# A change to a kernel

A Trainium2 kernel in Tile. Each change is traced through the code before it is run; then its result is given, and at the end why.

## The inputs

From the reference program:

~~~python
kernel_name = 'mk_decoder_postln_d1_seqx_r8_1fca56'
~~~

The reference program's inputs, by name, type and shape:

~~~text
x: float32 [32, 64, 512]
ctx_4096: float32 [32, 64, 512]
L0_attn_freqs_cos: float32 [1, 64]
L0_attn_freqs_sin: float32 [1, 64]
L0_attn_wq: float32 [4096, 512]
L0_attn_wk: float32 [1024, 512]
L0_attn_wv: float32 [1024, 512]
L0_attn_wo: float32 [512, 4096]
L0_attn_k_cache: float32 [128, 32, 8, 128]
L0_attn_v_cache: float32 [128, 32, 8, 128]
L0_attn_block_idx: int32 [16]
L0_xattn_Wq: float32 [512, 4096]
L0_xattn_bq: float32 [4096]
L0_xattn_Wkv: float32 [512, 2048]
L0_xattn_bkv: float32 [2048]
L0_xattn_Wo: float32 [4096, 512]
L0_xattn_bo: float32 [512]
L0_ffn_W: float32 [512, 512]
L0_ffn_b: float32 [512]
L0_ffn_A: float32 [8, 512, 16]
L0_ffn_B: float32 [8, 16, 512]
L0_ffn_p_scores: float32 [8]
~~~

## The kernel

This version passes the check below. Parts that the changes do not touch are left out, as marked.

~~~python
import math
from contextlib import ExitStack
import concourse.bass as bass
import concourse.tile as tile
from concourse import mybir
from concourse.masks import make_identity
from concourse._compat import with_exitstack
F32 = mybir.dt.float32
I32 = mybir.dt.int32
AF = mybir.ActivationFunctionType
ALU = mybir.AluOpType
AX = mybir.AxisListType
PSUM = bass.MemoryType.PSUM
P = 128
DIM = 512
NH, NKV, HD = 32, 8, 128
REP = NH // NKV
NT = 2048
SEQ = 64
TB = 512
NTB = NT // TB
TPB = TB // P
NC = DIM // P
BLOCK, NBLK, TOPK = 32, 128, 16
NSEL = BLOCK * TOPK
NKEY = NSEL + SEQ
NKC = (NKEY + P - 1) // P
HALF = NKEY // 2
SQ = 32
NQD = P // SQ
NBK = NKEY // SQ
MOVES = (
# ... lines 33 to 35 left out
SHARED, NPC = 4, 9
NE, RANK = 8, 16
LN_EPS = 1e-5
NORM_EPS = 1e-6
CLAMP = 0.5
SCALE = 1.0 / math.sqrt(HD)
# ... lines 42 to 72 left out
):
    nc = tc.nc
    const = ctx.enter_context(tc.tile_pool(name="const", bufs=1))
    act = ctx.enter_context(tc.tile_pool(name="act", bufs=1))
    small = ctx.enter_context(tc.tile_pool(name="small", bufs=4))
    big = ctx.enter_context(tc.tile_pool(name="big", bufs=1))
    dram = ctx.enter_context(tc.tile_pool(name="dram", bufs=1, space=bass.MemoryType.DRAM))
    ident = const.tile([P, P], F32, name="ident")
    make_identity(nc, ident)
    bk = const.tile([P, NKV], F32, name="bk")
    bv = const.tile([P, NKV], F32, name="bv")
    acc = [act.tile([P, TPB, DIM], F32, tag=f"acc{b}", name=f"acc{b}") for b in range(NTB)]
    xT = []
    def token_room(b, name):
        return act.tile([P, NC, TB], F32, tag=f"xT{b % 2}", name=name)
    def load_features(dst, src, tb, queue=nc.sync):
        queue.dma_start(
            out=dst, in_=src[:, tb * TB : (tb + 1) * TB].rearrange("(c p) n -> p c n", p=P)
        )
    def rows(src, tb):
        return src[tb * TB : (tb + 1) * TB, :].rearrange("(j p) f -> p j f", p=P)
    psum = []
    special = {}
    def bank(shape, name, tag=None):
        if tag in special:
            v = special[tag]
            return v.rearrange("p (a b) -> p a b", a=shape[1])
        return psum[-1].tile(shape, F32, tag=tag or "ps", name=name)
    def transpose_rows(src, dst, j, name, tag=None, eng=None):
        pt = bank([P, NC, P], name, tag)
        for c in range(NC):
            nc.tensor.transpose(pt[:, c, :], src[:, c * P : (c + 1) * P], ident)
        eng = eng or (nc.vector.tensor_copy if j % 2 else nc.scalar.copy)
        eng(dst[:, :, j * P : (j + 1) * P], pt)
    def transpose_block(tb, name):
        for j in range(TPB):
            transpose_rows(acc[tb][:, j, :], xT[tb], j, f"{name}_{tb}_{j}")
    def layernorm(tb, name):
        for part in layernorm_parts(tb, name):
            part()
    def layernorm_parts(tb, name, by_act=False):
        a = acc[tb]
        rstd = small.tile([P, TPB], F32, tag="rstd", name=f"rstd_{name}_{tb}")
        mv = small.tile([P, TPB, 2], F32, tag="mv", name=f"mv_{name}_{tb}")
        def stats():
            for j in range(TPB):
                st = small.tile([P, 6], F32, tag="st", name=f"st_{name}_{tb}_{j}")
                nc.vector.bn_stats(st, a[:, j, :])
                nc.vector.bn_aggr(mv[:, j, :], st)
            nc.vector.tensor_scalar_add(rstd, mv[:, :, 1], LN_EPS)
            nc.scalar.activation(rstd, rstd, AF.Sqrt)
        def scale():
            nc.vector.reciprocal(rstd, rstd)
            for j in range(TPB):
                nc.vector.tensor_scalar(
                    a[:, j, :], a[:, j, :], mv[:, j, 0:1], rstd[:, j : j + 1],
                    ALU.subtract, ALU.mult,
                )
        def scale_by_act():
            nc.vector.reciprocal(rstd, rstd)
            shift = small.tile([P, TPB], F32, tag="shift", name=f"shift_{name}_{tb}")
            nc.vector.scalar_tensor_tensor(shift, mv[:, :, 0], -1.0, rstd, ALU.mult, ALU.mult)
            for j in range(TPB):
                nc.scalar.activation(
                    a[:, j, :], a[:, j, :], AF.Identity, bias=shift[:, j : j + 1],
                    scale=rstd[:, j : j + 1],
                )
        return stats, scale_by_act if by_act else scale
    def layernorm_tile(tb, j, name):
        a = acc[tb][:, j, :]
        st = small.tile([P, 6], F32, tag="st", name=f"st_{name}_{tb}_{j}")
        nc.vector.bn_stats(st, a)
        mv = small.tile([P, 2], F32, tag="mv1", name=f"mv_{name}_{tb}_{j}")
        nc.vector.bn_aggr(mv, st)
        rstd = small.tile([P, 1], F32, tag="rstd1", name=f"rstd_{name}_{tb}_{j}")
        nc.vector.tensor_scalar_add(rstd, mv[:, 1:2], LN_EPS)
        nc.scalar.activation(rstd, rstd, AF.Sqrt)
        nc.vector.reciprocal(rstd, rstd)
        nc.vector.tensor_scalar(a, a, mv[:, 0:1], rstd, ALU.subtract, ALU.mult)
    HF = DIM // 2
    def quarter(i, j):
        return slice(2 * i, 2 * i + 2), slice(j * HF, (j + 1) * HF)
    def left_sums(eng, a11, a12, a21, a22, s):
        eng.tensor_tensor(s[3], a11, a21, ALU.subtract)
        eng.tensor_tensor(s[1], a21, a22, ALU.add)
        eng.tensor_tensor(s[2], s[1], a11, ALU.subtract)
        eng.tensor_tensor(s[4], a12, s[2], ALU.subtract)
    def right_sums(eng, b11, b12, b21, b22, t):
        eng.tensor_tensor(t[3], b22, b12, ALU.subtract)
        eng.tensor_tensor(t[1], b12, b11, ALU.subtract)
        eng.tensor_tensor(t[2], b22, t[1], ALU.subtract)
        eng.tensor_tensor(t[4], b21, t[2], ALU.subtract)
    def load_quarter(dst, src, i, j, queue=nc.sync):
        r = slice(i * HF, (i + 1) * HF)
        queue.dma_start(
            out=dst, in_=src[r, j * HF : (j + 1) * HF].rearrange("(c p) n -> p c n", p=P)
        )
    def operands(pre, name):
        return {i: big.tile([P, 2, HF], F32, tag=f"{pre}{i}", name=f"{name}_{i}")
                for i in range(1, 8)}
    def load_left(src, name, eng):
        w = operands("wq", name)
        s21 = w[5]
        for dst, (k, m) in ((w[1], (0, 0)), (w[2], (1, 0)), (w[4], (1, 1)), (s21, (0, 1))):
            load_quarter(dst, src, k, m)
        left_sums(eng, w[1], w[2], s21, w[4], {1: w[5], 2: w[6], 3: w[7], 4: w[3]})
        return w
    def load_right(src, name, eng, queue=nc.sync, first=None):
        w = first or load_right_first(src, name, queue)
        for i in range(3, 8):
            w[i] = big.tile([P, 2, HF], F32, tag=f"wo{i}", name=f"{name}_{i}")
        b12 = w[5]
        for dst, (k, n) in ((w[3], (1, 1)), (b12, (0, 1))):
            load_quarter(dst, src, k, n, queue)
        right_sums(eng, w[1], b12, w[2], w[3], {1: w[5], 2: w[6], 3: w[7], 4: w[4]})
        return w
    def load_right_first(src, name, queue=nc.sync):
        w = {i: big.tile([P, 2, HF], F32, tag=f"wo{i}", name=f"{name}_{i}") for i in (1, 2)}
        for i in (1, 2):
            load_quarter(w[i], src, i - 1, 0, queue)
        return w
    def token_sums(src, name, eng, pool=big, tag="tx"):
        b = {(i, j): src[:, quarter(i, j)[0], quarter(i, j)[1]]
             for i in range(2) for j in range(2)}
        t = {i: pool.tile([P, 2, HF], F32, tag=f"{tag}{i}", name=f"{name}_{i}")
             for i in range(1, 5)}
        right_sums(eng, b[0, 0], b[0, 1], b[1, 0], b[1, 1], t)
        return {1: b[0, 0], 2: b[1, 0], 3: b[1, 1], 4: t[4], 5: t[1], 6: t[2], 7: t[3]}
    def output_tiles(name):
        return [big.tile([P, 2, TB], F32, tag=f"oT{j}", name=f"{name}_{j}") for j in range(2)]
    def output_sums(o, name):
        a = {(i, j): o[j][:, :, i * HF : (i + 1) * HF] for i in range(2) for j in range(2)}
        t = {i: big.tile([P, 2, HF], F32, tag=f"so{i}", name=f"{name}_{i}") for i in range(1, 5)}
        sub = ALU.subtract
        nc.gpsimd.tensor_tensor(t[1], a[1, 0], a[1, 1], ALU.add)
        nc.gpsimd.tensor_tensor(t[2], t[1], a[0, 0], sub)
        nc.gpsimd.tensor_tensor(t[3], a[0, 0], a[1, 0], sub)
        nc.gpsimd.tensor_tensor(t[4], a[0, 1], t[2], sub)
        return {1: a[0, 0], 2: a[0, 1], 3: t[4], 4: a[1, 1], 5: t[1], 6: t[2], 7: t[3]}
    class Product:
        def __init__(self, left, right, name, tags):
            self.left, self.right, self.name, self.tags = left, right, name, tags
            self.banks = {}
            self.reads = []
        def read(self):
            while self.reads:
                self.reads.pop(0)()
        def mul(self, b, i, first=False):
            if first:
                self.banks[b] = bank([P, 2, HF], f"{self.name}{b}", self.tags[b])
            for m in range(2):
                for k in range(2):
                    nc.tensor.matmul(
                        self.banks[b][:, m, :], self.left[i][:, k, m * P : (m + 1) * P],
                        self.right[i][:, k, :], start=(first and m + k == 0),
                        stop=(m + k == 2), skip_group_check=True,
                    )
            return self.banks[b]
    class Queries(Product):
        def __init__(self, left, right, qT, name, tags, bias=None):
            super().__init__(left, right, name, tags)
            self.c = {(i, j): qT[:, quarter(i, j)[0], quarter(i, j)[1]]
                      for i in range(2) for j in range(2)}
            self.bias = bias
            self.early = False
        def final(self, y, i, j):
            c = self.c[i, j]
            if self.bias is None:
                nc.vector.tensor_tensor(c, y, c, ALU.add)
                return
            for m in range(2):
                nc.vector.scalar_tensor_tensor(
                    c[:, m, :], y[:, m, :], self.bias[2 * i + m], c[:, m, :], ALU.add, ALU.add
                )
        def step(self, i):
            c = self.c
            assert not self.reads
            if i == 1:
                nc.scalar.copy(c[1, 0], self.mul("x", 1, True))
            elif i == 2:
                x = self.mul("x", 2)
                if self.bias is None:
                    nc.scalar.copy(c[0, 0], x)
                else:
                    for m in range(2):
                        nc.scalar.activation(
                            c[0, 0][:, m, :], x[:, m, :], AF.Identity, bias=self.bias[m]
                        )
            elif i == 6:
                y = self.mul("y", 6, True)
                self.reads.append(lambda: nc.vector.tensor_tensor(c[0, 1], y, c[1, 0], ALU.add))
            elif i == 7:
                y = self.mul("y", 7)
                k = c[1, 1] if self.early else c[1, 0]
                self.reads.append(lambda: nc.vector.tensor_tensor(c[1, 1], y, k, ALU.add))
            elif i == 4:
                y = self.mul("y", 4)
                self.reads.append(lambda: self.final(y, 1, 0))
            elif i == 5 and self.early:
                z = self.mul("z", 5, True)
                self.reads.append(lambda: nc.vector.tensor_tensor(c[1, 1], z, c[1, 0], ALU.add))
            elif i == 5:
                z = self.mul("z", 5, True)
                self.corner = lambda: self.final(z, 1, 1)
            elif i == 3:
                z = self.mul("z", 3)
                self.reads.append(lambda: self.final(z, 0, 1))
    class Projection(Product):
        def __init__(self, left, right, tb, name, tags):
            super().__init__(left, right, name, tags)
            self.acc = acc[tb]
            self.c = {(i, j): acc[tb][:, quarter(i, j)[0], quarter(i, j)[1]]
                      for i in range(2) for j in range(2)}
        def add(self, y, i, j):
            c = self.c[i, j]
            self.reads.append(lambda: nc.vector.tensor_tensor(c, y, c, ALU.add))
        def step(self, i):
            assert not self.reads
            if i == 1:
                x = self.mul("x", 1, True)
                self.add(x, 0, 1)
                rest = self.acc[:, 2:, :].rearrange("p m (k n) -> p m k n", k=2)
                self.reads.append(lambda: nc.vector.tensor_tensor(
                    rest, x[:, :, None, :].to_broadcast([P, 2, 2, HF]), rest, ALU.add
                ))
            elif i == 2:
                self.add(self.mul("x", 2), 0, 0)
            elif i == 6:
                self.add(self.mul("y", 6, True), 0, 1)
            elif i == 7:
                self.add(self.mul("y", 7), 1, 1)
            elif i == 4:
                self.add(self.mul("y", 4), 1, 0)
            elif i == 5:
                self.add(self.mul("z", 5, True), 1, 1)
            elif i == 3:
                self.add(self.mul("z", 3), 0, 1)
    class KeysValues(Product):
        def __init__(self, left, right, c, bias, name, tags):
            super().__init__(left, right, name, tags)
            self.c, self.bias = c, bias
        def mul(self, b, i, first=False):
            if first:
                self.banks[b] = bank([P, 2, HF], f"{self.name}{b}", self.tags[b])
            o, w, t = self.banks[b], self.left[i], self.right[i]
            for k in range(2):
                nc.tensor.matmul(
                    o[:, 0, :], w[:, k, :HD], t[:, k, :], start=(first and k == 0),
                    stop=False, skip_group_check=True,
                )
            for m in range(2):
                for k in range(2):
                    nc.tensor.matmul(
                        o[:, 1, m * HD : (m + 1) * HD], t[:, k, m * P : (m + 1) * P],
                        w[:, k, HD:], start=False, stop=(m + k == 2), skip_group_check=True,
                    )
            return o
        def copy(self, dst, src, i):
            nc.scalar.activation(dst[:, 0, :], src[:, 0, :], AF.Identity, bias=self.bias[i])
            nc.scalar.copy(dst[:, 1, :], src[:, 1, :])
        def add(self, dst, a, b):
            self.reads.append(lambda: nc.vector.tensor_tensor(dst, a, b, ALU.add))
        def step(self, i):
            c = self.c
            assert not self.reads
            if i == 1:
                x = self.mul("x", 1, True)
                self.copy(c[0, 1], x, 0)
                self.copy(c[1, 0], x, 1)
            elif i == 2:
                self.copy(c[0, 0], self.mul("x", 2), 0)
            elif i == 6:
                y = self.mul("y", 6, True)
                self.add(c[0, 1], y, c[0, 1])
            elif i == 5:
                self.z = self.mul("z", 5, True)
            elif i == 7:
                y = self.mul("y", 7)
                self.add(c[1, 1], y, c[1, 0])
                self.add(c[1, 1], self.z, c[1, 1])
            elif i == 4:
                y = self.mul("y", 4)
                self.add(c[1, 0], y, c[1, 0])
            elif i == 3:
                z = self.mul("z", 3)
                self.add(c[0, 1], z, c[0, 1])
    kv_all = [[dram.tile([P, 2, 2, HF], F32, name=f"kv{g}_{tb}") for tb in range(NTB)]
              for g in range(NKV)]
    KV_ORDER = (1, 6, 5, 7, 2, 4, 3)
    def load_kv_left(gp, pre):
        w = operands(pre, f"xwkv{gp}")
        s21 = w[5]
        for dst, (k, m) in ((w[1], (0, 0)), (w[2], (1, 0)), (w[4], (1, 1)), (s21, (0, 1))):
            for i in range(2):
                c0 = (i * NKV + 2 * gp + m) * HD
                nc.sync.dma_start(
                    out=dst[:, :, i * HD : (i + 1) * HD],
                    in_=xwkv[k * HF : (k + 1) * HF, c0 : c0 + HD].rearrange(
                        "(c p) n -> p c n", p=P
                    ),
                )
        left_sums(nc.gpsimd, w[1], w[2], s21, w[4], {1: w[5], 2: w[6], 3: w[7], 4: w[3]})
        return w
    def keys_values(gp, tb, tiles, tags):
        c = {(i, j): tiles[i][:, j, :, :] for i in range(2) for j in range(2)}
        bias = [bk[:, 2 * gp + i : 2 * gp + i + 1] for i in range(2)]
        return KeysValues(kvw[gp], encR[tb], c, bias, f"kv{gp}_{tb}", tags)
    def store_kv(gp, tb, tiles):
        for i in range(2):
            nc.sync.dma_start(out=kv_all[2 * gp + i][tb], in_=tiles[i])
    kvw, encT, encR = {}, {}, {}
    later = []
    with ExitStack() as ph:
        kv = ph.enter_context(tc.tile_pool(name="kv", bufs=2))
        kc = ph.enter_context(tc.tile_pool(name="kc", bufs=1))
        psum.append(ph.enter_context(tc.tile_pool(name="sps", bufs=1, space=PSUM)))
        sc = ph.enter_context(tc.tile_pool(name="sc", bufs=2, space=PSUM))
        sb = ph.enter_context(tc.tile_pool(name="sa", bufs=2))
        begin = ExitStack()
        begin.enter_context(tc.manual_schedule(engines={
            mybir.EngineType.PE, mybir.EngineType.DVE, mybir.EngineType.Pool,
            mybir.EngineType.Activation, mybir.EngineType.SP,
        }))
        NKT = NSEL // P
        blk = kc.tile([P, NKT], I32, name="blk")
        nc.sync.dma_start(out=blk, in_=block_idx)
        xTs = {0: token_room(0, "xT0")}
        wq0 = operands("wq", "wq0")
        q = {(i, j): xTs[0][:, quarter(i, j)[0], quarter(i, j)[1]]
             for i in range(2) for j in range(2)}
        for i, j, n, (k, m) in ((0, 0, 1, (0, 0)), (1, 0, 2, (1, 0)), (0, 1, 5, (0, 1)), (1, 1, 4, (1, 1))):
            load_quarter(q[i, j], xT_in, i, j, (nc.sync, nc.scalar)[i and j])
            load_quarter(wq0[n], wqT[:, : REP * HD], k, m, (nc.scalar, nc.sync)[n == 5])
        cs = kc.tile([P, HD // 2], F32, name="cs")
        sn = kc.tile([P, HD // 2], F32, name="sn")
        for dst, src in ((cs, cos), (sn, sin)):
            nc.sync.dma_start(out=dst, in_=src.partition_broadcast(P))
        off_i = kc.tile([P, 1], I32, name="off_i")
        for i in range(P // BLOCK):
            nc.gpsimd.iota(
                off_i[i * BLOCK : (i + 1) * BLOCK, :], pattern=[[0, 1]], base=0,
                channel_multiplier=1,
            )
        off = kc.tile([P, 1], F32, name="off")
        nc.vector.tensor_copy(off, off_i)
        nc.vector.tensor_scalar(off, off, float(NKV), None, ALU.mult)
        blk_f = kc.tile([P, NKT], F32, name="blk_f")
        nc.vector.tensor_copy(blk_f, blk)
        row_f = kc.tile([P, NKT], F32, name="row_f")
        nc.vector.tensor_scalar(row_f, blk_f, float(BLOCK * NKV), off, ALU.mult, ALU.add)
        k_rows = k_cache.rearrange("n (h d) -> (n h) d", d=HD)
        v_rows = v_cache.rearrange("n (h d) -> (n h) d", d=HD)
        rows_cur, kn_cur, kr_cur, wkv_cur, kTs, vs = {}, {}, {}, {}, {}, {}
        def load_group(g, queue=nc.scalar):
            ws = []
            for tag, src in (("wk", wkT), ("wv", wvT)):
                w = kv.tile([P, NC, HD], F32, tag=tag, name=f"{tag}{g}", bufs=1)
                queue.dma_start(
                    out=w, in_=src[:, g * HD : (g + 1) * HD].rearrange("(c p) n -> p c n", p=P)
                )
                ws.append(w)
            wkv_cur[g] = ws
        def gather(g, dst, src, t):
            nc.gpsimd.indirect_dma_start(
                out=dst[:, t, :], out_offset=None, in_=src,
                in_offset=bass.IndirectOffsetOnAxis(ap=rows_cur[g][:, t : t + 1], axis=0),
            )
        def gather_keys(g, t):
            if t == 0:
                rows_cur[g] = kv.tile([P, NKT], I32, tag="row", name=f"row{g}")
                kn_cur[g] = kv.tile([P, NKT, HD], F32, tag="kn", name=f"kn{g}", bufs=1)
                kr_cur[g] = kv.tile([P, NKT, HD], F32, tag="kr", name=f"kr{g}", bufs=1)
                vs[g] = kv.tile([P, NKC, HD], F32, tag="v", name=f"v{g}")
            if g == 0:
                if t == 0:
                    nc.vector.tensor_scalar(rows_cur[g], row_f, 0.0, None, ALU.add)
            else:
                nc.vector.tensor_scalar(
                    rows_cur[g][:, t : t + 1], row_f[:, t : t + 1], float(g), None, ALU.add
                )
            gather(g, kn_cur[g], k_rows, t)
        def gather_values(g, t):
            gather(g, vs[g], v_rows, t)
        def rotate(g, t0=0, t1=NKT):
            kn = kn_cur[g][:, t0:t1, :].rearrange("p t (d two) -> p t d two", two=2)
            k4 = kr_cur[g][:, t0:t1, :].rearrange("p t (d two) -> p t d two", two=2)
            shape = [P, t1 - t0, HD // 2]
            c3 = cs[:, None, :].to_broadcast(shape)
            s3 = sn[:, None, :].to_broadcast(shape)
            tmp = kv.tile(shape, F32, tag="tmp", name=f"kt{g}_{t0}", bufs=1)
            tmq = kv.tile(shape, F32, tag="tmq", name=f"kq{g}_{t0}", bufs=1)
            e, o = kn[:, :, :, 0], kn[:, :, :, 1]
            nc.gpsimd.tensor_tensor(k4[:, :, :, 1], o, c3, ALU.mult)
            nc.vector.tensor_tensor(tmq, e, s3, ALU.mult)
            nc.vector.tensor_tensor(k4[:, :, :, 0], e, c3, ALU.mult)
            nc.vector.tensor_tensor(tmp, o, s3, ALU.mult)
            nc.gpsimd.tensor_tensor(k4[:, :, :, 1], k4[:, :, :, 1], tmq, ALU.subtract)
            nc.vector.tensor_tensor(k4[:, :, :, 0], k4[:, :, :, 0], tmp, ALU.add)
        x64 = kc.tile([P, NC, SEQ], F32, name="x64")
        def new_keys(g):
            wk, wv = wkv_cur.pop(g)
            src = xTs[0] if g == 0 else x64
            kTs[g] = kv.tile([P, NKEY], F32, tag="kT", name=f"kT{g}")
            new = bank([P, 1, TB], f"new{g}", "po1")[:, 0, :]
            pk, pv = new[:, :SEQ], new[:, P : 2 * P]
            for c in range(NC):
                nc.tensor.matmul(
                    pk, wk[:, c, :], src[:, c, :SEQ], start=(c == 0), stop=(c == NC - 1),
                    skip_group_check=True,
                )
            for c in range(NC):
                for i in range(2):
                    nc.tensor.matmul(
                        pv[i * SEQ : (i + 1) * SEQ, :], src[:, c, :SEQ], wv[:, c, :],
                        start=False, stop=(c == NC - 1), skip_group_check=True,
                    )
            nc.scalar.activation(
                kTs[g].rearrange("p (s b k) -> p s b k", s=2, k=SQ)[:, :, SHARED, :],
                pk.rearrange("p (s k) -> p s k", s=2), AF.Copy, scale=nrm2,
            )
            nc.scalar.copy(vs[g][:, NKT, :], pv)
        def cached_keys(g, tag="po1"):
            kr = kr_cur.pop(g)
            pt = bank([P, NKT, P], f"pkt{g}", tag)
            for t in range(NKT):
                nc.tensor.transpose(pt[:, t, :], kr[:, t, :], ident)
            dst = kTs[g].rearrange("p (s b k) -> p s b k", s=2, k=SQ)
            for r0, b0 in ((0, 0), (2, SHARED + 1)):
                nc.scalar.activation(
                    dst[:, :, b0 : b0 + NKT, :],
                    pt[:, :, r0 * SQ : (r0 + 2) * SQ].rearrange("p t (s k) -> p s t k", s=2),
                    AF.Copy, scale=SCALE,
                )
        units = [(g, tb, h) for g in range(NKV) for tb in range(NTB) for h in range(REP)]
        qTs, Ts, pTs, oTs, pos, ps_ = {}, {}, {}, {}, {}, {}
        def scores(n, i):
            g, tb, h = units[n]
            u = f"{g}_{tb}_{h}_{i}"
            s = sc.tile([P, 2, 512], F32, tag="sc", name=f"s{u}")
            for a in range(2):
                nc.tensor.matmul(
                    s[:, a, :HALF], qTs[n // REP][:, units[n][2], i * P : (i + 1) * P],
                    kTs[g][:, a * HALF : (a + 1) * HALF], start=True, stop=True,
                )
            nmax = small.tile([P, 1], F32, tag="nmax", name=f"nmax{u}")
            nc.vector.tensor_reduce(nmax, s[:, :, :HALF], AX.XY, ALU.max, negate=True)
            p = sb.tile([P, NKEY], F32, tag="p", name=f"p{u}", bufs=4)
            den = small.tile([P, 1], F32, tag="den", name=f"den{u}")
            nc.scalar.activation(
                p.rearrange("q (a k) -> q a k", a=2), s[:, :, :HALF], AF.Exp,
                bias=nmax, accum_out=den,
            )
            if i == 0:
                Ts[n] = sb.tile([P, NBK, TPB, SQ], F32, tag="T", name=f"T{g}_{tb}_{h}")
                flush()
            else:
                turn(n, i - 1)
            nc.vector.reciprocal(den, den)
            nc.vector.tensor_scalar(p, p, den, None, ALU.mult)
            ps_[n, i] = p
            if i == TPB - 1:
                turn(n, i)
        def turn(n, i):
            nc.vector.transpose(
                Ts[n][:, :, i, :], ps_.pop((n, i)).rearrange("q (b k) -> q b k", k=SQ)
            )
        def move(n, ranges=range(NQD), queue=nc.sync):
            if n // 2 not in pTs:
                pTs[n // 2] = sb.tile([P, NQD, NPC, P], F32, tag="pT", name=f"pT{n // 2}")
            for r in ranges:
                b0, nb, c0 = MOVES[n % 2][r]
                for a in range(NQD):
                    queue.dma_start(
                        out=pTs[n // 2][r * SQ : (r + 1) * SQ, a, c0 : c0 + nb, :],
                        in_=Ts[n][a * SQ : (a + 1) * SQ, b0 : b0 + nb, :, :].rearrange(
                            "p b t k -> p b (t k)"
                        ),
                    )
        def weighted(n, rows, v, chunk, **marks):
            nc.tensor.matmul(
                pos[n].rearrange("d (a q) -> d a q", a=NQD), vs[units[n][0]][rows, v, :],
                pTs[n // 2][rows, :, chunk, :], skip_group_check=True, **marks,
            )
        def values(n, c0, c1):
            g, tb, h = units[n]
            if c0 == 0:
                pos[n] = bank([P, TB], f"po{g}_{tb}_{h}", f"po{n % 2}")
            for c in range(c0, c1):
                chunk = c if n % 2 == 0 else SHARED + 1 + c
                weighted(n, slice(0, P), c, chunk, start=(c == 0), stop=False)
        def shared_values(n):
            for i in range(2):
                rows = slice(i * SEQ, (i + 1) * SEQ)
                weighted(n - 1 + i, rows, NKT, SHARED, start=False, stop=True)
            b = n // REP
            g, tb, h = units[n]
            o = big.tile([P, 2, TB], F32, tag=f"oT{h // 2}", name=f"oT{g}_{tb}_{h // 2}")
            oTs.setdefault(b, []).append(o)
            for i in range(2):
                nc.scalar.copy(
# ... lines 573 to 576 left out
            if h == REP - 1:
                left = output_sums(oTs.pop(b), f"so{g}_{tb}")
                pjs[b] = Projection(left, wo_cur[g], tb, f"w{g}_{tb}", {k: "w" for k in "xyz"})
        wq_cur, wo_cur, tok, qrs, pjs, reads = {}, {}, {}, {}, {}, []
        wo_next = {}
        ORDER = (1, 2, 6, 7, 4, 5, 3)
        N = len(units)
        NB = N // REP
        PER = NTB * REP
        def columns(g):
            return slice(g * REP * HD, (g + 1) * REP * HD)
        def start_queries(b, tags):
            g, tb, _ = units[b * REP]
            qTs[b] = big.tile([P, REP, TB], F32, tag="qT", name=f"qT{g}_{tb}", bufs=2)
            qrs[b] = Queries(wq_cur[g], tok.pop(b), qTs[b], f"q{g}_{tb}", tags)
        def q_step(n):
            b = n // REP + 1
            if b < NB:
                if b not in qrs:
                    start_queries(b, {"x": "q", "y": "w" if b == 1 else "q", "z": "q"})
                    qrs[b].todo = list((1, 2, 6, 5, 7, 3, 4) if b == 1 else ORDER)
                    qrs[b].early = b == 1
                i = qrs[b].todo.pop(0)
                qrs[b].step(i)
                reads.append(qrs[b].read)
                if i in (5, 7) and not qrs[b].early and not {5, 7} & set(qrs[b].todo):
                    reads.append(qrs[b].corner)
        def w_step(b):
            if not 0 <= b < NB:
                return
            pj = pjs[b]
            if not hasattr(pj, "todo"):
                pj.todo = list(ORDER)
            i = pj.todo.pop(0)
            pj.step(i)
            reads.append(pj.read)
            g, tb, _ = units[b * REP]
            if tb == NTB - 1 and g + 1 < NKV:
                src, name = woT[columns(g + 1), :], f"wo{g + 1}"
                if i == 2:
                    wo_next[g + 1] = load_right_first(src, name)
                if not pj.todo:
                    wo_cur[g + 1] = load_right(src, name, nc.gpsimd, first=wo_next.pop(g + 1))
            if not pj.todo:
                del pjs[b]
        def flush():
            while reads:
                reads.pop(0)()
        load_group(0, nc.sync)
        cs2 = kc.tile([P, 1], F32, name="cs2")
        sn2 = kc.tile([P, 1], F32, name="sn2")
        for dst, src in ((cs2, cos2), (sn2, sin2)):
            nc.sync.dma_start(out=dst, in_=src)
        nrm2 = kc.tile([P, 1], F32, name="nrm2")
        for dst, src in ((bk, xbk), (bv, xbv)):
            nc.sync.dma_start(out=dst, in_=src)
        xTs[1] = token_room(1, "xT1")
        load_features(xTs[1], xT_in, 1)
        wo_cur[0] = load_right_first(woT[columns(0), :], "wo0")
        special["s0"] = sc.tile([P, 2, 512], F32, tag="sc", name="startbank")[:, 0, :]
        sub = ALU.subtract
        t = {i: big.tile([P, 2, HF], F32, tag=f"tx{i}", name=f"tx0_{i}") for i in range(1, 5)}
        for j in range(NKT):
            gather_keys(0, j)
        nc.vector.tensor_tensor(t[1], q[0, 1], q[0, 0], sub)
        nc.vector.tensor_tensor(wq0[7], wq0[1], wq0[5], sub)
        nc.vector.tensor_tensor(wq0[5], wq0[5], wq0[4], ALU.add)
        nc.vector.tensor_tensor(t[2], q[1, 1], t[1], sub)
        nc.vector.tensor_tensor(wq0[6], wq0[5], wq0[1], sub)
        nc.vector.tensor_tensor(wq0[3], wq0[2], wq0[6], sub)
        nc.vector.tensor_tensor(nrm2, cs2, cs2, ALU.mult)
        nc.vector.tensor_tensor(sn2, sn2, sn2, ALU.mult)
        nc.vector.tensor_tensor(nrm2, nrm2, sn2, ALU.add)
        nc.vector.tensor_scalar(nrm2, nrm2, SCALE, None, ALU.mult)
        wq_cur[0] = wq0
        tok[0] = {1: q[0, 0], 2: q[1, 0], 3: q[1, 1], 4: t[4], 5: t[1], 6: t[2], 7: t[3]}
        start_queries(0, {"x": "q", "y": "w", "z": "po0"})
        first = qrs[0]
        c = first.c
        first.step(1)
        first.step(2)
        z = first.mul("z", 5, True)
        y = first.mul("y", 6, True)
        new_keys(0)
        rotate(0, 0, NKT // 2)
        nc.vector.tensor_tensor(c[1, 1], z, c[1, 0], ALU.add)
        nc.vector.tensor_tensor(c[0, 1], y, c[1, 0], ALU.add)
        rotate(0, NKT // 2, NKT)
        for j in range(NKT):
            gather_values(0, j)
        cached_keys(0, "s0")
        nc.gpsimd.tensor_copy(x64, xTs[0][:, :, :SEQ])
        nc.vector.tensor_tensor(t[3], q[1, 1], q[0, 1], sub)
        nc.vector.tensor_tensor(t[4], q[1, 0], t[2], sub)
        tok[1] = token_sums(xTs[1], "tx1", nc.gpsimd)
        wo_cur[0] = load_right(woT[columns(0), :], "wo0", nc.gpsimd, first=wo_cur[0])
        def last_products(i):
            if i == 3:
                first.mul("z", 3)
                reads.append(lambda: nc.vector.tensor_tensor(c[0, 1], z, c[0, 1], ALU.add))
            elif i == 7:
                first.mul("y", 7)
                reads.append(lambda: nc.vector.tensor_tensor(c[1, 1], y, c[1, 1], ALU.add))
            else:
                first.mul("y", 4)
                reads.append(lambda: nc.vector.tensor_tensor(c[1, 0], y, c[1, 0], ALU.add))
        begin.close()
        ph.enter_context(tc.manual_schedule(engines={
            mybir.EngineType.PE, mybir.EngineType.DVE, mybir.EngineType.Activation
        }))
        short = {0, 1, 2, *range(N - REP, N - 1)}
        gathers = {4: 0, 5: 1, 6: 2, 8: 3}
        for n in range(N):
            b, h = divmod(n, REP)
            g, r = units[n][0], n % PER
            if r == REP and g + 1 < NKV:
                load_group(g + 1)
            if r in gathers and g + 1 < NKV:
                gather_keys(g + 1, gathers[r])
            if 0 < n <= PER:
                b2, j = divmod(n - 1, TPB)
                nc.scalar.dma_start(out=acc[b2][:, j, :], in_=rows(x, b2)[:, j, :])
            if r == 2 * REP and g + 1 < NKV:
                later.append(lambda g=g: new_keys(g + 1))
            if r == 2 * REP + 1 and g + 1 < NKV:
                rotate(g + 1)
                later.append(lambda g=g: cached_keys(g + 1))
            if n == N - REP:
                encT[0] = big.tile([P, NC, TB], F32, tag="qT", name="encT0", bufs=2)
                load_features(encT[0], encT_in, 0)
            steps = {0: "qwqw", 1: "qw q", 2: "wqwq", 3: "w qw"}[h]
            def step(place):
                if n < REP:
                    i = {(0, 0): 3, (0, 1): 7, (0, 3): 4}.get((n, place))
                    if i:
                        last_products(i)
                    elif (n, place) in ((0, 2), (1, 0), (1, 1), (1, 2), (1, 3), (2, 0), (2, 2)):
                        q_step(n)
                elif steps[place] == "q":
                    q_step(n)
                elif steps[place] == "w":
                    w_step(b - 2 if h < 2 else b - 1)
                flush()
            def spare_bank():
                if n % 2 == 0 and later:
                    later.pop(0)()
            scores(n, 0)
            step(0)
            spare_bank()
            scores(n, 1)
            if n - 1 in short:
                move(n - 1, (3,), nc.scalar)
            if n >= 2:
                values(n - 2, 0, 2 if n % 2 == 0 else 3)
            step(1)
            scores(n, 2)
            step(2)
            if r in gathers and g + 1 < NKV:
                gather_values(g + 1, gathers[r])
            scores(n, 3)
            if n >= 2:
                values(n - 2, 2 if n % 2 == 0 else 3, NKT)
                if n % 2:
                    shared_values(n - 2)
            step(3)
            spare_bank()
            if h == REP - 1:
                if b + 2 < NB:
                    g2, tb2, _ = units[(b + 2) * REP]
                    if tb2 == 0:
                        wq_cur[g2] = load_left(wqT[:, columns(g2)], f"wq{g2}", nc.gpsimd)
                    tok[b + 2] = token_sums(xTs.pop(b + 2), f"tx{g2}_{tb2}", nc.gpsimd)
                elif b + 2 == NB:
                    kvw[0] = load_kv_left(0, "wq")
                else:
                    encR[0] = token_sums(encT[0], "te0", nc.gpsimd)
            if h == REP - 1 and b + 3 < NB or n == 0:
                b2 = b + 3 if n else 2
                xTs[b2] = token_room(b2, f"xT{b2}")
                load_features(xTs[b2], xT_in, b2 % NTB)
            move(n, (0, 1, 2) if n in short else range(NQD))
        encT[1] = big.tile([P, NC, TB], F32, tag="qT", name="encT1", bufs=2)
        load_features(encT[1], encT_in, 1)
        room = sb.tile([P, NBK, TPB, SQ], F32, tag="T", name="kvroom")
# ... lines 761 to 766 left out
        def kv_step(*steps):
            for i in steps:
                kv0.step(i)
                flush()
                kv0.read()
        spare = sc.tile([P, 2, 512], F32, tag="sc", name="kvbank")
        special["y2"], special["z2"] = spare[:, 0, :], spare[:, 1, :]
        flush()
        values(N - 2, 0, NKT)
# ... lines 776 to 791 left out
        store_kv(0, 0, tiles)
        encR[1] = token_sums(encT[1], "te1", nc.gpsimd, tag="so")
        for i in (6, 5, 7, 3, 4):
            pj.step(i)
            pj.read()
        psum.pop()
    with ExitStack() as ph:
        cb = ph.enter_context(tc.tile_pool(name="cb", bufs=1))
        kp = ph.enter_context(tc.tile_pool(name="kp", bufs=2))
        bq = cb.tile([P, NH], F32, name="bq")
        bo = cb.tile([P, DIM], F32, name="bo")
        nc.scalar.dma_start(out=bq, in_=xbq)
        nc.scalar.dma_start(out=bo, in_=xbo.partition_broadcast(P))
        bz = cb.tile([P, DIM], F32, name="bz")
        pe = cb.tile([P, 1], F32, name="pe")
        wq_cur, wo_cur, right = {}, {}, {}
        for tb in range(NTB):
            xT.append(token_room(tb, f"x1T{tb}") if tb < 2 else
                      cb.tile([P, NC, TB], F32, name=f"x1T{tb}"))
        def load_xq(g):
            src = xwq[:, g * REP * HD : (g + 1) * REP * HD]
            wq_cur[g] = load_left(src, f"xwq{g}", nc.gpsimd)
        def load_xo(g):
            wo_cur[g] = load_right(xwo[g * REP * HD : (g + 1) * REP * HD, :], f"xwo{g}", nc.gpsimd)
        with ExitStack() as st:
            ke = st.enter_context(tc.tile_pool(name="ke", bufs=1))
            psum.append(st.enter_context(tc.tile_pool(name="kps", bufs=1, space=PSUM)))
# ... lines 819 to 821 left out
            for tb in range(2, NTB):
                encT[tb] = ke.tile([P, NC, TB], F32, tag=f"encT{tb}", name=f"encT{tb}")
# ... lines 824 to 826 left out
            def rows_turn(src, dst, j, name):
                transpose_rows(src, dst, j, name, f"t{turns[0] % 2}")
                turns[0] += 1
            pairs = [(gp, tb) for gp in range(NKV // 2) for tb in range(NTB)][1:]
            for k, (gp, tb) in enumerate(pairs):
                if gp == 1:
                    stats, scale = layernorm_parts(tb, "a")
                    fill += [lambda: None, stats, lambda: None, scale]
                if gp == 2:
                    fill += [lambda tb=tb, j=j: rows_turn(
                        acc[tb][:, j, :], xT[tb], j, f"x1_{tb}_{j}") for j in range(TPB)]
                tiles = [ke.tile([P, 2, 2, HF], F32, tag=f"c{i}", name=f"c{gp}_{tb}_{i}", bufs=2)
                         for i in range(2)]
                pr = keys_values(gp, tb, tiles, {z: f"{z}{k % 2}" for z in "xyz"})
                for i in KV_ORDER:
                    pr.step(i)
                    pr.read()
                    if fill:
                        fill.pop(0)()
                if gp == 0 and tb < NTB - 1:
                    encR[tb + 1] = token_sums(
                        encT[tb + 1], f"te{tb + 1}", nc.gpsimd, ke, f"te{tb + 1}_"
                    )
                store_kv(gp, tb, tiles)
                if tb == NTB - 1 and gp < 2:
                    kvw[gp + 2] = load_kv_left(gp + 2, ("wq", "wo")[gp])
                if tb == NTB - 1 and gp == 2:
                    load_xq(0)
                if gp == 3 and tb == 0:
                    right[0] = token_sums(xT[0], "txx0", nc.gpsimd)
            load_xo(0)
            psum.pop()
        sb = ph.enter_context(tc.tile_pool(name="xa", bufs=2))
        cb2 = ph.enter_context(tc.tile_pool(name="cb2", bufs=1))
        psum.append(ph.enter_context(tc.tile_pool(name="xps", bufs=4, space=PSUM)))
        sc = ph.enter_context(tc.tile_pool(name="xsc", bufs=2, space=PSUM))
        pp = ph.enter_context(tc.tile_pool(name="xpo", bufs=1, space=PSUM))
        NPR = TPB // 2
        units = [(g, tb) for g in range(NKV) for tb in range(NTB)]
        kvs, qTs, ss, Ts, pTs, oTs, pjs = {}, {}, {}, {}, {}, {}, {}
        def load_kv(n):
            g, tb = units[n]
            kvs[n] = kp.tile([P, 2, 2, HF], F32, tag="kv", name=f"kvx{g}_{tb}")
            nc.sync.dma_start(out=kvs[n], in_=kv_all[g][tb])
        XYZ = {k: "ps" for k in "xyz"}
        def queries(n):
            g, tb = units[n]
            u = f"x{g}_{tb}"
            qTs[n] = big.tile([P, REP, TB], F32, tag="qT", name=f"qT{u}", bufs=2)
            bias = [bq[:, hh : hh + 1] for hh in range(g * REP, (g + 1) * REP)]
            q = Queries(wq_cur[g], right.pop(n), qTs[n], f"q{u}", XYZ, bias)
            return q
        def scores(n):
            for pr in range(2):
                g, tb = units[n]
                s = sc.tile([P, 2 * REP, SEQ], F32, tag="sc", name=f"sx{g}_{tb}_{pr}")
# ... lines 883 to 892 left out
        def largest(n, pr):
            mxs[pr] = small.tile([P, 2 * REP], F32, tag="mx", name=f"mx{n}_{pr}")
            nc.vector.tensor_reduce(mxs[pr], ss[n, pr], AX.X, ALU.max)
        def exponentials(n, pr):
            g, tb = units[n]
            s = ss.pop((n, pr))
            shape = [P, 2 * REP, SEQ]
            es[pr] = e = sb.tile(shape, F32, tag="e", name=f"ex{g}_{tb}_{pr}")
            nc.vector.tensor_tensor(e, s, mxs[pr][:, :, None].to_broadcast(shape), ALU.subtract)
            nc.scalar.activation(e, e, AF.Exp, scale=SCALE)
        def denominators(n, pr):
            dens[pr] = den = small.tile([P, 2 * REP], F32, tag="xden", name=f"denx{n}_{pr}")
            nc.vector.tensor_reduce(den, es[pr], AX.X, ALU.add)
        def weights(n, pr):
            e, den = es[pr], dens[pr]
            nc.vector.reciprocal(den, den)
            nc.vector.tensor_tensor(
                e, e, den[:, :, None].to_broadcast([P, 2 * REP, SEQ]), ALU.mult
            )
        def turn(n, pr):
            g, tb = units[n]
            if pr == 0:
                Ts[n] = sb.tile([P, 2, TPB * REP, SQ], F32, tag="T", name=f"Tx{g}_{tb}", bufs=1)
            nc.vector.transpose(
                Ts[n][:, :, pr * 2 * REP : (pr + 1) * 2 * REP, :].rearrange("p k r j -> p r k j"),
                es[pr].rearrange("p r (k i) -> p r k i", i=SQ),
            )
        def move(n):
            g, tb = units[n]
            T = Ts.pop(n)
            pT = sb.tile([P, 2, TPB * REP * SQ], F32, tag="pT", name=f"pTx{g}_{tb}", bufs=1)
# ... lines 924 to 932 left out
        def attend(n):
# ... lines 934 to 937 left out
            for pr in range(2):
                for b in range(2):
                    name = f"pox{g}_{tb}_{pr}_{b}"
                    po[pr, b] = (bank([P, 2, REP * SEQ], name) if pr else
                                 pp.tile([P, 2, REP * SEQ], F32, tag=f"po{b}", name=name))
# ... lines 943 to 969 left out
        def project(n, *steps):
            g, tb = units[n]
            for i in steps:
                pjs[n].step(i)
                pjs[n].read()
            if steps[-1] == 4:
                del pjs[n]
                if g == NKV - 1:
                    stats, scale = layernorm_parts(tb, "x", by_act=True)
                    stats()
                    scales.append(scale)
                    later.append(lambda: transpose_block(tb, "x2"))
        def load_ffn():
            wf = cb2.tile([P, NC, DIM], F32, name="wf")
            nc.sync.dma_start(out=wf, in_=wT.rearrange("(c p) n -> p c n", p=P))
            af = cb2.tile([P, NC, NE * RANK], F32, name="af")
            nc.sync.dma_start(out=af, in_=fa.rearrange("(c p) n -> p c n", p=P))
            bm = cb2.tile([P, DIM], F32, name="bm")
# ... lines 988 to 995 left out
        def feed_forward(tb):
# ... lines 997 to 1002 left out
            uT = sb.tile([P, TB], F32, tag="uT", name=f"uT{tb}")
            nc.vector.tensor_scalar(uT, pu, pe, None, ALU.mult)
            for i in range(TPB):
# ... lines 1006 to 1016 left out
                nrm = small.tile([P, 2], F32, tag="nrm", name=f"nrm{u}")
                sqm = sb.tile([P, DIM], F32, tag="en", name=f"sqm{u}", bufs=3)
                nc.scalar.activation(sqm, pm, AF.Square, accum_out=nrm[:, 1:2])
                z = sb.tile([P, DIM], F32, tag="en", name=f"z{u}", bufs=3)
                nc.vector.tensor_tensor(z, pz, bz, ALU.add)
                sqz = sb.tile([P, DIM], F32, tag="en", name=f"sqz{u}", bufs=3)
# ... lines 1023 to 1025 left out
                gam = small.tile([P, 1], F32, tag="gam", name=f"gam{u}")
# ... lines 1027 to 1034 left out
        def next_tokens(n, part):
# ... lines 1036 to 1040 left out
            for i in (4,) if part else (1, 2, 3):
                next_t[i] = big.tile([P, 2, HF], F32, tag=f"tx{i}", name=f"txx{n}_{i}")
# ... lines 1043 to 1051 left out
        N = len(units)
# ... lines 1053 to 1056 left out
        }))
        def parts(n, *made):
            for part, pr in made:
                if n < N:
                    part(n, pr)
        def steps(n, *made):
            if n >= 0:
                project(n, *made)
# ... lines 1065 to 1137 left out
def kernel(**inputs):
# ... lines 1139 to 1172 left out
    for name, a in laid.items():
        a = np.ascontiguousarray(a)
        arrays[f"in_{name}"] = a
        args.append(
            nc.dram_tensor(f"in_{name}", a.shape, mybir.dt.from_np(a.dtype), kind="ExternalInput").ap()
        )
    args.append(nc.dram_tensor("out_0", (NT, DIM), F32, kind="ExternalOutput").ap())
# ... lines 1180 to 1184 left out
~~~

## The check

Each version is built for the chip and then run in the instruction-level simulator with its race detector on. The run must end, and the outputs must be finite and agree with the reference within bounds. A version can fail by a data race, a semaphore race, a deadlock, NaN or inf, wrong values, a read of memory that it has not written, or a refusal by the build. The simulator fills memory that was never written with NaN and refuses most reads of bytes that still belong to an earlier tile. Tile gives a tile its slot at its first write; tiles of one tag take their slots in the order in which the code first writes them, while other ready work may be reordered; a deadlock over slots is found when the kernel is built. The race detector takes semaphore waits and drains, with what follows from them, as order. Queue order serves between TensorE's matmuls and transposes, except in the row-tile case below; on another engine it does not order a compute instruction's write after an earlier compute instruction's read, whatever the distance. It also counts as data races, when nothing orders them, two engines on one PSUM bank and 32-partition quadrant, reads included; two matmuls from different row tiles of one tiling mode into one bank and quadrant; and two Pool instructions in which different Q7 cores both read or both write the same 16 partitions, the cores being counted from each operand's start partition. A wait on an engine's compute instruction covers its earlier compute instructions. Most reads of SBUF or PSUM bytes last written under another tensor's name are refused, padding included.

## Change 1, to the kernel above

~~~diff
--- before.py
+++ after.py
@@ -400,13 +400,19 @@
         wq0 = operands("wq", "wq0")
         q = {(i, j): xTs[0][:, quarter(i, j)[0], quarter(i, j)[1]]
              for i in range(2) for j in range(2)}
-        for i, j, n, (k, m) in ((0, 0, 1, (0, 0)), (1, 0, 2, (1, 0)), (0, 1, 5, (0, 1)), (1, 1, 4, (1, 1))):
-            load_quarter(q[i, j], xT_in, i, j, (nc.sync, nc.scalar)[i and j])
-            load_quarter(wq0[n], wqT[:, : REP * HD], k, m, (nc.scalar, nc.sync)[n == 5])
         cs = kc.tile([P, HD // 2], F32, name="cs")
         sn = kc.tile([P, HD // 2], F32, name="sn")
-        for dst, src in ((cs, cos), (sn, sin)):
-            nc.sync.dma_start(out=dst, in_=src.partition_broadcast(P))
+        cs2 = kc.tile([P, 1], F32, name="cs2")
+        sn2 = kc.tile([P, 1], F32, name="sn2")
+        for i, k in ((0, 1), (1, 2)):
+            load_quarter(q[i, 0], xT_in, i, 0)
+            load_quarter(wq0[k], wqT[:, : REP * HD], i, 0, nc.scalar)
+        for dst, src in ((cs, cos.partition_broadcast(P)), (sn, sin.partition_broadcast(P)),
+                         (cs2, cos2), (sn2, sin2)):
+            nc.sync.dma_start(out=dst, in_=src)
+        special["s0"] = sc.tile([P, 2, 512], F32, tag="sc", name="startbank")[:, 0, :]
+        for _ in range(8):
+            nc.tensor.matmul(special["s0"][:, :P], ident, ident, start=True, stop=True)
         off_i = kc.tile([P, 1], I32, name="off_i")
         for i in range(P // BLOCK):
             nc.gpsimd.iota(
@@ -528,7 +534,10 @@
             else:
                 turn(n, i - 1)
             nc.vector.reciprocal(den, den)
-            nc.vector.tensor_scalar(p, p, den, None, ALU.mult)
+            if n == 0 or n < REP - 1 and i % 2:
+                nc.scalar.activation(p, p, AF.Copy, scale=den)
+            else:
+                nc.vector.tensor_scalar(p, p, den, None, ALU.mult)
             ps_[n, i] = p
             if i == TPB - 1:
                 turn(n, i)
@@ -622,28 +631,20 @@
         def flush():
             while reads:
                 reads.pop(0)()
-        load_group(0, nc.sync)
-        cs2 = kc.tile([P, 1], F32, name="cs2")
-        sn2 = kc.tile([P, 1], F32, name="sn2")
-        for dst, src in ((cs2, cos2), (sn2, sin2)):
-            nc.sync.dma_start(out=dst, in_=src)
+        load_group(0)
+        for i, k in ((0, 5), (1, 4)):
+            load_quarter(q[i, 1], xT_in, i, 1)
+            load_quarter(wq0[k], wqT[:, : REP * HD], i, 1, nc.scalar)
         nrm2 = kc.tile([P, 1], F32, name="nrm2")
         for dst, src in ((bk, xbk), (bv, xbv)):
             nc.sync.dma_start(out=dst, in_=src)
         xTs[1] = token_room(1, "xT1")
         load_features(xTs[1], xT_in, 1)
         wo_cur[0] = load_right_first(woT[columns(0), :], "wo0")
-        special["s0"] = sc.tile([P, 2, 512], F32, tag="sc", name="startbank")[:, 0, :]
         sub = ALU.subtract
         t = {i: big.tile([P, 2, HF], F32, tag=f"tx{i}", name=f"tx0_{i}") for i in range(1, 5)}
         for j in range(NKT):
             gather_keys(0, j)
-        nc.vector.tensor_tensor(t[1], q[0, 1], q[0, 0], sub)
-        nc.vector.tensor_tensor(wq0[7], wq0[1], wq0[5], sub)
-        nc.vector.tensor_tensor(wq0[5], wq0[5], wq0[4], ALU.add)
-        nc.vector.tensor_tensor(t[2], q[1, 1], t[1], sub)
-        nc.vector.tensor_tensor(wq0[6], wq0[5], wq0[1], sub)
-        nc.vector.tensor_tensor(wq0[3], wq0[2], wq0[6], sub)
         nc.vector.tensor_tensor(nrm2, cs2, cs2, ALU.mult)
         nc.vector.tensor_tensor(sn2, sn2, sn2, ALU.mult)
         nc.vector.tensor_tensor(nrm2, nrm2, sn2, ALU.add)
@@ -655,31 +656,34 @@
         c = first.c
         first.step(1)
         first.step(2)
-        z = first.mul("z", 5, True)
-        y = first.mul("y", 6, True)
         new_keys(0)
         rotate(0, 0, NKT // 2)
-        nc.vector.tensor_tensor(c[1, 1], z, c[1, 0], ALU.add)
-        nc.vector.tensor_tensor(c[0, 1], y, c[1, 0], ALU.add)
         rotate(0, NKT // 2, NKT)
+        cached_keys(0, "s0")
+        nc.gpsimd.tensor_tensor(wq0[7], wq0[1], wq0[5], sub)
+        nc.gpsimd.tensor_tensor(wq0[5], wq0[5], wq0[4], ALU.add)
+        nc.gpsimd.tensor_tensor(wq0[6], wq0[5], wq0[1], sub)
+        nc.gpsimd.tensor_tensor(wq0[3], wq0[2], wq0[6], sub)
+        nc.vector.tensor_tensor(t[1], q[0, 1], q[0, 0], sub)
+        nc.vector.tensor_tensor(t[2], q[1, 1], t[1], sub)
+        tok[1] = token_sums(xTs[1], "tx1", nc.gpsimd)
         for j in range(NKT):
             gather_values(0, j)
-        cached_keys(0, "s0")
         nc.gpsimd.tensor_copy(x64, xTs[0][:, :, :SEQ])
-        nc.vector.tensor_tensor(t[3], q[1, 1], q[0, 1], sub)
-        nc.vector.tensor_tensor(t[4], q[1, 0], t[2], sub)
-        tok[1] = token_sums(xTs[1], "tx1", nc.gpsimd)
         wo_cur[0] = load_right(woT[columns(0), :], "wo0", nc.gpsimd, first=wo_cur[0])
-        def last_products(i):
-            if i == 3:
-                first.mul("z", 3)
-                reads.append(lambda: nc.vector.tensor_tensor(c[0, 1], z, c[0, 1], ALU.add))
-            elif i == 7:
-                first.mul("y", 7)
-                reads.append(lambda: nc.vector.tensor_tensor(c[1, 1], y, c[1, 1], ALU.add))
-            else:
-                first.mul("y", 4)
-                reads.append(lambda: nc.vector.tensor_tensor(c[1, 0], y, c[1, 0], ALU.add))
+        def last_products(*made):
+            for i in made:
+                b, k, (ci, cj), old = {
+                    5: ("z", 5, (1, 1), c[1, 0]), 6: ("y", 6, (0, 1), c[1, 0]),
+                    3: ("z", 3, (0, 1), c[0, 1]), 7: ("y", 7, (1, 1), c[1, 1]),
+                    4: ("y", 4, (1, 0), c[1, 0]),
+                }[i]
+                r = first.mul(b, k, i in (5, 6))
+                nc.vector.tensor_tensor(c[ci, cj], r, old, ALU.add)
+                if i == 5:
+                    nc.vector.tensor_tensor(t[3], q[1, 1], q[0, 1], sub)
+                elif i == 6:
+                    nc.vector.tensor_tensor(t[4], q[1, 0], t[2], sub)
         begin.close()
         ph.enter_context(tc.manual_schedule(engines={
             mybir.EngineType.PE, mybir.EngineType.DVE, mybir.EngineType.Activation
@@ -707,10 +711,9 @@
             steps = {0: "qwqw", 1: "qw q", 2: "wqwq", 3: "w qw"}[h]
             def step(place):
                 if n < REP:
-                    i = {(0, 0): 3, (0, 1): 7, (0, 3): 4}.get((n, place))
-                    if i:
-                        last_products(i)
-                    elif (n, place) in ((0, 2), (1, 0), (1, 1), (1, 2), (1, 3), (2, 0), (2, 2)):
+                    if n == 0 and place < 3:
+                        last_products(*((5,), (6, 3, 7), (4,))[place])
+                    elif n == 0 or n == 1 or n == 2 and place in (0, 2):
                         q_step(n)
                 elif steps[place] == "q":
                     q_step(n)
~~~

### Trace

1. Hunks in order.
- Hunk 1: loads only `q[0,0]`, `q[1,0]`, `wq0[1]`, `wq0[2]` early. It moves the `cs2` and `sn2` loads and the `startbank` tile (tag `sc`, 2 slots) up, and adds 8 matmuls into `special["s0"][:, :P]`.
- Hunk 2: the scaling of `p` by `den` runs on ScalarE for n = 0 and for odd i of n = 1, 2.
- Hunk 3: `load_group(0)` goes to the scalar queue. `q[0,1]`, `q[1,1]`, `wq0[5]`, `wq0[4]` are loaded here. Six VectorE sums are removed.
- Hunk 4: the `wq0` sums move to GpSimd. `t[1]` and `t[2]` are written later, `tok[1]` is made earlier, and `last_products` now makes products 5 and 6 and first writes `t[3]`, `t[4]` (tags `tx3`, `tx4`, pool `big`, bufs=1).
- Hunk 5: `step` at n = 0 makes (5), (6, 3, 7), (4) and a `q_step` at place 3.

2. Weight quarters. `load_quarter(dst, src, i, j)` takes row half i and column half j. Before the change: `wq0[1]`=(0,0), `wq0[2]`=(1,0), `wq0[5]`=(0,1), `wq0[4]`=(1,1). After it, hunk 1 gives 1=(0,0) and 2=(1,0), and hunk 3 gives 5=(0,1) and 4=(1,1). The mapping is the same, and all four `q` quarters are loaded. `new_keys(0)` reads `xTs[0][:, c, :SEQ]`, which lies in column half 0, loaded in hunk 1.

3. Warm-up matmuls. The output is [128,128] fp32 in the first bank of `startbank`, both operands are `ident` in SBUF, and each has `start=True`. All eight use the full array, so no two row tiles meet. `cached_keys(0, "s0")` later transposes into all 512 columns of the same view before ScalarE reads it. These are TensorE writes after TensorE writes, and the check accepts queue order for them. The tile remains the first written under tag `sc`, ahead of `s0_0_0_0`.

4. ScalarE scaling. `nc.scalar.activation(p, p, AF.Copy, scale=den)` has the form of the `AF.Copy, scale=nrm2` line in `new_keys`: a [P,1] fp32 SBUF scale and no bias. The Trainium skill, "ScalarE: Activation LUTs", allows scale as a per-partition pointer operand. `den` comes from the VectorE `reciprocal`, and `p` is next read by the VectorE transpose in `turn`. Both are tile dependencies that Tile covers with semaphores.

5. GpSimd sums. The order 7, 5, 6, 3 is kept, so `wq0[7]` reads `wq0[5]` before it is overwritten. All operands are SBUF and start at partition 0, so each core keeps its own 16 partitions. The inputs were loaded in hunks 1 and 3. This place is closed.

6. Accumulation order of block 0. Bank y now gets 6 (first), read into `c[0,1]` with `c[1,0]`, then 7, read into `c[1,1]`, then 4, read into `c[1,0]`. Bank z gets 5 (first), read into `c[1,1]` with `c[1,0]`, then 3, read into `c[0,1]`. Each read follows its `mul` at once, and `c[1,0]` is overwritten last. The sums equal the old ones.

7. Do the scores read `qTs[0]` before it is complete? `scores(0, i)` reads head 0 at columns i·128. Head 0 and 1 lie in `c[0,*]`, heads 2 and 3 in `c[1,*]`. i = 0, 1 lie in `c[0,0]`, finished by `first.step(2)`. i = 2, 3 lie in `c[0,1]`, finished at place 1 (products 6, 3), which precedes `scores(0, 2)`. Head 2 is first read at n = 2, after product 4 at (0,2). No early read.

8. Count of `q_step` for b = 1: (0,3), four at n = 1, (2,0), (2,2) make 7, equal to the `todo` list (1, 2, 6, 5, 7, 3, 4). Product 6 opens tag `w` at (1,1), after block 0's y bank (`w`) is last read at (0,2). Tag `po0` holds block 0's z until (0,1), and `values(0, ...)` opens it at n = 2. The PSUM tags change hands in order.

9. Slots of tags `tx1`..`tx4`. `big` has `bufs=1`, so each tag has one slot. Two sets of tiles made in the prologue share these tags: `t` (`tx0_i`, from `tag=f"tx{i}"`) and those of `token_sums(xTs[1], "tx1", nc.gpsimd)`, whose default is `pool=big, tag="tx"` (`tx1_i`). A tile gets its slot at its first write, in the order the code writes. Before the change all four `t[i]` were written before `tok[1] = token_sums(...)`.

10. Order of first writes after the change.
- `tx1`: `tx0_1` (VectorE), then `tx1_1`.
- `tx2`: `tx0_2`, then `tx1_2`.
- `tx3`: `right_sums` begins with `eng.tensor_tensor(t[3], b22, b12, ...)`, writing `tx1_3` in the prologue. `tx0_3` is written only in `last_products` at `i == 5`, at n = 0 place 0. So `tx1_3` takes the slot first.
- `tx4`: `tx1_4` in the prologue, then `tx0_4` at `i == 6`.

11. Does the `tx3` slot come free in time? `tx1_3` is `tok[1][7]`, read by product 7 of block 1, the fifth `q_step`, at (1,3). `tx0_3` cannot be written until that matmul ends. The write of `tx0_3` is on VectorE at (0,0), and `first.mul("y", 7)` at (0,1) reads it as `tok[0][7]`. PE and DVE are under `tc.manual_schedule`, which by its name holds code order; its exact rules are not printed. In that order, block 1's product 7 sits on TensorE behind block 0's product 7, which needs `tx0_3`, which needs block 1's product 7. That is a cycle.

12. Does the cycle depend on queue order? Test it on data alone, with `tx4` and `tx2`. `tx1_4` is written by `t[4] = b21 - t[2]`, which reads `tx1_2`. `tx1_2` needs the `tx2` slot, held by `tx0_2` until its last reader. One reader is `nc.vector.tensor_tensor(t[4], q[1, 0], t[2], sub)`, the first write of `tx0_4`. That write must follow `tx1_4` in tag `tx4`'s order and needs its slot. So `tx1_4` waits on `tx1_2`, which waits on the release of `tx0_2`, which waits on the write of `tx0_4`, which waits on `tx1_4`. No reordering of ready work breaks this loop, and each tag has one slot only.

13. Remaining places. `gather_values`, the `x64` copy and `load_right` sit on the Pool queue behind `token_sums`, so they would stall as well; their operands are unchanged. No tile is added or enlarged, so space is as before. Lines of `shared_values` are left out, and nothing here rests on them.

14. Weighing. Steps 2 to 8 close: the loads, the warm-up matmuls, the ScalarE scaling, the product order and the bank tags hold. Steps 10 to 12 give a circular wait over the single slots of `tx2`, `tx3` and `tx4`, and the loop of step 12 holds on every schedule. A deadlock over slots is found when the kernel is built, so it comes before any run-time fault. The forecast is a deadlock reported at build.

Verdict before the run: it deadlocks (chance of passing: 4 in 100).

### Result

The version deadlocked.

~~~text
DeadlockException: Deadlock detected!
Tile xT2_387 (needed by I-388, InstDMACopy from kernel.py::89) is waiting for a slot of tag 'xT0' of pool 'act' (bufs=1); all of that tag's slots are held by xT0_131.
Tile xT3_632 (needed by I-633, InstDMACopy from kernel.py::89) is waiting for a slot of tag 'xT1' of pool 'act' (bufs=1); all of that tag's slots are held by xT1_184.
Tile wq1_1_1427 (needed by I-1434, InstDMACopy from kernel.py::167) is waiting for a slot of tag 'wq1' of pool 'big' (bufs=1); all of that tag's slots are held by wq0_1_132.
Tile wq1_2_1428 (needed by I-1435, InstDMACopy from kernel.py::167) is waiting for a slot of tag 'wq2' of pool 'big' (bufs=1); all of that tag's slots are held by wq0_2_133.
Tile wq1_4_1430 (needed by I-1436, InstDMACopy from kernel.py::167) is waiting for a slot of tag 'wq4' of pool 'big' (bufs=1); all of that tag's slots are held by wq0_4_135.
Tile wq1_5_1431 (needed by I-1437, InstDMACopy from kernel.py::167) is waiting for a slot of tag 'wq5' of pool 'big' (bufs=1); all of that tag's slots are held by wq0_5_136.
Tile wo1_1_2082 (needed by I-2084, InstDMACopy from kernel.py::167) is waiting for a slot of tag 'wo1' of pool 'big' (bufs=1); all of that tag's slots are held by wo0_1_186.
Tile wo1_2_2083 (needed by I-2085, InstDMACopy from kernel.py::167) is waiting for a slot of tag 'wo2' of pool 'big' (bufs=1); all of that tag's slots are held by wo0_2_187.
Tile wo1_3_2366 (needed by I-2371, InstDMACopy from kernel.py::167) is waiting for a slot of tag 'wo3' of pool 'big' (bufs=1); all of that tag's slots are held by wo0_3_292.
Tile wo1_5_2368 (needed by I-2372, InstDMACopy from kernel.py::167) is waiting for a slot of tag 'wo5' of pool 'big' (bufs=1); all of that tag's slots are held by wo0_5_294.
Tile tx1_2_272 (needed by I-277, InstTensorTensor from kernel.py::163) is waiting for a slot of tag 'tx2' of pool 'big' (bufs=1); all of that tag's slots are held by tx0_2_191.
[cut]
~~~

## Trying a fix

Steps 10 to 12 found it: `tx1_2` waits on `tx2`, held by `tx0_2`, exactly as the message prints. The lines for `tx3` and `tx4` are cut. This repair writes both `tx0_3` and `tx0_4` before `tok[1]`; placing them there leaves the deferred products alone.

~~~diff
--- before.py
+++ after.py
@@ -667,4 +667,6 @@
         nc.vector.tensor_tensor(t[1], q[0, 1], q[0, 0], sub)
         nc.vector.tensor_tensor(t[2], q[1, 1], t[1], sub)
+        nc.vector.tensor_tensor(t[3], q[1, 1], q[0, 1], sub)
+        nc.vector.tensor_tensor(t[4], q[1, 0], t[2], sub)
         tok[1] = token_sums(xTs[1], "tx1", nc.gpsimd)
         for j in range(NKT):
@@ -681,8 +683,4 @@
                 r = first.mul(b, k, i in (5, 6))
                 nc.vector.tensor_tensor(c[ci, cj], r, old, ALU.add)
-                if i == 5:
-                    nc.vector.tensor_tensor(t[3], q[1, 1], q[0, 1], sub)
-                elif i == 6:
-                    nc.vector.tensor_tensor(t[4], q[1, 0], t[2], sub)
         begin.close()
         ph.enter_context(tc.manual_schedule(engines={
~~~

All four `tx0` tiles are now written before their `tx1` successors, and block 0's products release them by (0, 2), before block 1 first reads a `tx1` tile at (1, 1). The risk is the Pool queue: `gather_values` stands behind `token_sums`, which waits for those products. The gathered values are first needed at n = 2, so no loop closes. Bank tags and operands keep their order, and no space is added. Chance of passing: 88 in 100.

The patched version passed the check.

The run confirms that writing all four `tx0_i` tiles before `tok[1]` removes the deadlock; the patched version was not run on a chip. The patch cures the fault for the check. It gives up the deferral of the `t[3]` and `t[4]` sums. Another place to mend is to move the `token_sums` call below both deferred writes, but above the `q_step` at (0,3), which takes `tok[1]`. In "The lines for `tx3` and `tx4` are cut", that such lines exist is not shown.

## Why change 1 failed

The check states the rule: a tile takes its slot at its first write, in code order within its tag. In the passing kernel, the `t[3]` and `t[4]` sums stood directly above the `token_sums` call, so every `tx0_i` tile had its slot first. With one slot for each `tx` tag in `big`, the order of change 1 cannot be scheduled. The message prints one edge of the loop, `tx1_2` waiting for `tx0_2`; the other edges are read from the code.

On a chip. The build stops while the instructions are being ordered, so no program exists and nothing reaches a chip.

The trace in hindsight. The forecast was right. Step 12 decided it, because its loop rests on data and on the order of slots within a tag, not on queue order. Step 8 holds in "Product 6 opens tag `w` at (1,1)": the `todo` order 1, 2, 6 falls on (0,3), (1,0), (1,1). Step 11 rested on a guess about `tc.manual_schedule`; the printed message does not confirm its `tx3` cycle, and the patched version removes it too. Step 13 is too wide about `load_right`: only its sums are on the Pool queue. Its loads go out on `nc.sync`, and the message shows `wo0_3` and `wo0_5` holding their slots. The patched version keeps the warm-up matmuls, the ScalarE scaling, the GpSimd sums and the new order of block 0's products, so its pass agrees with steps 2 to 8 for the check only, and no run tested those parts singly.

To carry over. When the first write of a tile is moved later, list every other tile of its tag and check which now takes a slot first. Then check whether a write or a last use of a tile now ahead of it waits for the moved write, through data, through queue order or through another tag's slot. With few slots, one at worst, such a wait closes a loop.
